# A change to a kernel

A Trainium2 kernel in Tile. Each change is traced through the code before it is run; then its result is given, and at the end why.

## The inputs

The reference program's inputs, by name, type and shape:

~~~text
x: float32 [4, 8, 512, 512]
L0_conv_Wq: float32 [512, 512]
L0_conv_bnq_g: float32 [512]
L0_conv_bnq_b: float32 [512]
L0_conv_bnq_m: float32 [512]
L0_conv_bnq_v: float32 [512]
L0_conv_Wk: float32 [512, 512]
L0_conv_bnk_g: float32 [512]
L0_conv_bnk_b: float32 [512]
L0_conv_bnk_m: float32 [512]
L0_conv_bnk_v: float32 [512]
L0_conv_Wv: float32 [512, 512]
L0_conv_bnv_g: float32 [512]
L0_conv_bnv_b: float32 [512]
L0_conv_bnv_m: float32 [512]
L0_conv_bnv_v: float32 [512]
L0_conv_Wp: float32 [512, 512]
L0_conv_bnp_g: float32 [512]
L0_conv_bnp_b: float32 [512]
L0_conv_bnp_m: float32 [512]
L0_conv_bnp_v: float32 [512]
L0_conv_bias_table: float32 [1023, 8]
L0_conv_gate_scale: float32 [512]
L0_conv_gate_shift: float32 [512]
L1_conv_w: float32 [8, 1, 13, 13]
L2_conv_weight: float32 [8, 8, 3, 3]
L2_conv_bias: float32 [8]
L3_conv_weight: float32 [8, 8, 3, 3]
L3_conv_bias: float32 [8]
~~~

## The kernel

This version passes the check below. Parts that the changes do not touch are left out, as marked.

~~~python
import math
from contextlib import ExitStack
import numpy as np
import concourse.bass as bass
import concourse.tile as tile
from concourse import bass_isa, mybir
from concourse._compat import with_exitstack
from concourse.masks import make_identity
F32 = mybir.dt.float32
BF16 = mybir.dt.bfloat16
F16 = mybir.dt.float16
F32R = mybir.dt.float32r
F8 = mybir.dt.float8e4
AF = mybir.ActivationFunctionType
ALU = mybir.AluOpType
AX = mybir.AxisListType
PSUM = bass.MemoryType.PSUM
P = 128
T, B, N, D, H = 4, 8, 512, 512, 8
DH = D // H
NC = N // P
SQ = 32
G = 4
PAIR = B // G
EPS = 1e-5
MAX_Q = 127.0
ROUND = 12582912.0
K1, R1 = 13, 6
PH, NV = 4, D // 4
# ... lines 30 to 32 left out
SHIFTS = 4
# ... lines 34 to 36 left out
OCT, QUAD = 8, 4
HALF, QP = P // 2, P // 4
W2_N = N // W2_ROWS
N_PREP = W2_N // 2 + 1
N_3 = W2_N // 2 + 1
LAG = 2
HN = N // 2
SPIKE = 2.0**-6
HEADS_HELD = 4
RING = W2_N + 2 * LAG + 5
BN = [f"L0_conv_bn{n}_{s}" for n in "qkvp" for s in "gbmv"]
COLS = BN + ["L0_conv_gate_scale", "L0_conv_gate_shift"]
# ... lines 49 to 63 left out
    def rows(n, first_out, slots):
        into = np.zeros((3, B, 2, n, n, B), np.float32)
        for o in range(n):
            for k in range(2):
                for i, row in enumerate(slots):
                    dy = row + k * n - (o + first_out) + 1
                    if 0 <= dy < 3:
                        into[dy, np.arange(B), k, o, i, np.arange(B)] = 1
        return into.reshape(3 * B, -1)
# ... lines 73 to 75 left out
def network(ctx: ExitStack, tc: tile.TileContext, i: dict, out: bass.AP):
# ... lines 77 to 80 left out
    const = ctx.enter_context(tc.tile_pool(name="const", bufs=1))
    small = ctx.enter_context(tc.tile_pool(name="small", bufs=2))
    block = const.tile([P, P], F32, name="block")
    nc.gpsimd.dma_start(block, i["c128"][:, :P])
    ident = const.tile([P, P], F32, name="ident")
    make_identity(nc, ident)
    n_half = PAIR * N * 2
    avg = const.tile([P, P], F32, name="avg")
    nc.vector.memset(avg, 1.0 / n_half)
    neg_half = const.tile([P, 4 * G], F32, name="neg_half")
# ... lines 91 to 93 left out
    ):
        mean, m2 = stats[:, :, :, 1], stats[:, :, :, 2]
        gs = [P, n_groups]
        buf = small.tile([P, n_groups, n], F32, tag="gbuf", name=f"gbuf_{name}", bufs=1)
        part_sum = small.tile(gs, F32, tag="gsum", name=f"gsum_{name}")
        m = small.tile(gs, F32, tag=f"gmean_{bufs}", name=f"gmean_{name}", bufs=bufs)
        r = small.tile(gs, F32, tag=f"grstd_{bufs}", name=f"grstd_{name}", bufs=bufs)
        masks = mask.unsqueeze(1).to_broadcast([P, n_groups, n]) if mask is not None else None
        def over_partitions(src):
            nc.vector.tensor_reduce(part_sum, src, AX.X, ALU.add)
            if share is not None:
                nc.vector.tensor_scalar_mul(part_sum, part_sum, share)
            yield
            ps = psum.tile(gs, F32, tag="misc", name=f"gps_{name}")
            nc.tensor.matmul(ps, lhsT=weights, rhs=part_sum, start=True, stop=True)
            yield
            return ps
# ... lines 111 to 127 left out
    def group_stats(*args, **kwargs):
        steps = group_steps(*args, **kwargs)
        while True:
            try:
                next(steps)
            except StopIteration as end:
                return end.value
    r1 = const.tile([P, G, T], F32, name="r1")
    mr1 = const.tile([P, G, T], F32, name="mr1")
    band1d = tc.dram_tile([K1_P, W1_OUT * B * SHIFTS * PH], F32, name="band1d")
    w_sum = const.tile([P, B], F32, name="w_sum")
    def norm1(g, psum):
        m, r = group_stats(
            st1[g].rearrange("p t b c k (h z) -> p t (b c k h) z", z=3), T, PAIR * NC * 4, None,
            avg, psum, f"x1_{g}", n_each=D // 4, share=0.5,
        )
        nc.vector.tensor_copy(r1[:, g, :], r)
        nc.vector.tensor_mul(mr1[:, g, :], m, r)
    first = ctx.enter_context(ExitStack())
    shared = first.enter_context(tc.tile_pool(name="shared", bufs=1))
    st1 = [shared.tile([P, T, PAIR, NC, 2, 6], F32, name=f"st1_{g}") for g in range(2)] * 2
# ... lines 149 to 152 left out
    def pool(name, bufs=1, **where):
        return tc.tile_pool(name=name, bufs=bufs, reuse_waits="tile", **where)
    late = ctx.enter_context(pool("late", side="right"))
    c_late = late.tile([P, P + G + 1], F32, name="c_late")
# ... lines 157 to 159 left out
    m2 = late.tile([P, T, G], F32, name="m2")
    r2 = late.tile([P, T, G], F32, name="r2")
    most = late.tile([P, G], F32, name="most")
# ... lines 163 to 167 left out
    with ExitStack() as s:
        ps_1 = s.enter_context(pool("ps_2", space=PSUM))
        st2 = s.enter_context(pool("st2")).tile(
# ... lines 171 to 192 left out
):
    nc = tc.nc
    half_scale = 0.5 / math.sqrt(D)
    def pool(name, bufs=1, **where):
        return s.enter_context(tc.tile_pool(name=name, bufs=bufs, **where))
    ps_mm = pool("ps_mm", 7, space=PSUM)
    ps_1 = pool("ps_1", space=PSUM)
    w_raw = shared.tile([P, 3, NC, D], F32, tag="raw", name="w_raw")
    w_sums = shared.tile([P, 3, 3, 2, HN], F32, tag="sums", name="w_sums")
    eye = shared.tile([K1_P, SHIFTS, M1], F32, name="eye")
    at_w = {"k": 0, "v": 1, "q": 2}
    tables = pool("tables", HEADS_HELD)
    spiking = pool("spiking")
    xqp = pool("xq0")
    x_raw = pool("x_raw", 3)
    wpool = pool("w0")
    c_kv = wpool.tile([P, 2, 2, HN], F32, name="c2_kv")
    c_q = wpool.tile([P, NC], F32, name="c2_q")
    values = wpool.tile([P, 3], F32, name="values")
    nc.vector.memset(values, 1.0)
    nc.vector.memset(values[:, :1], SPIKE)
    c_p = wpool.tile([P, D], F32, name="c2_p")
    wpT = [wpool.tile([P, NC, D], F32R, name=f"wp_{j}") for j in range(2)]
    cols = wpool.tile([P, len(COLS), NC], F32, name="cols")
    a_half = wpool.tile([P, 4, NC], F32, name="a_half")
    c_half = wpool.tile([P, 4, NC], F32, name="c_half")
    xp = pool("x0", 4)
    small0 = pool("s0", 4)
    x1p = pool("x1p", 3)
    state = pool("state")
    work = pool("work")
    def load_weights(n, engine):
        rows = i[f"wT_{n}"].rearrange("(q c a) e -> q a c e", c=NC, a=SQ)
        for q in range(P // SQ):
            engine.dma_start(w_raw[q * SQ : (q + 1) * SQ, at_w[n]], rows[q])
    nc.scalar.dma_start(cols.rearrange("p a b -> p (a b)"), i["cols"])
    bn = cols[:, :16, :].rearrange("p (n s) c -> p n s c", s=4)
    def batch_norms():
        neg_half = wpool.tile([P, 4, NC], F32, name="nh0")
# ... lines 232 to 245 left out
    def as_rows_of(cols, rows):
        n = cols.shape[1]
        ps = ps_1.tile([n, P], F32, tag="misc", name="ps_rows")
        nc.tensor.transpose(ps, cols, ident)
        nc.scalar.copy(rows[:n], ps)
        return rows[:n]
    def along_free(rows, j):
        n = rows.shape[0]
        ps = ps_mm.tile([P, D], F32, tag="mm", name="ps_free")
        for c in range(NC):
            at = NC * j + c
            nc.tensor.matmul(
                ps[:, c * P : (c + 1) * P], lhsT=ident[:n, at : at + 1].to_broadcast([n, P]),
                rhs=rows, start=c == 0, stop=True, skip_group_check=True,
            )
        return ps
    def phases(x):
        return x.rearrange("p (v g) -> p g v", g=PH)
    def scale_weights(n):
        j = "qkvp".index(n)
        scale = along_free(a_rows, j)
        for k in range(NC):
            w = w_raw[:, at_w[n], k, :]
            nc.vector.tensor_mul(w, w, scale)
    def shift_kv():
        for n in "kv":
            ps = along_free(c_rows, "qkv".index(n))
            nc.scalar.mul(c_kv[:, :, at_w[n], :], ps.rearrange("p (o e) -> p o e", o=2), 2.0)
    def w_quarter(i, o):
        return w_raw[:, :, 2 * i : 2 * i + 2, o * HN : (o + 1) * HN]
    w_of = {
        1: w_quarter(0, 0), 2: w_quarter(1, 0), 3: w_quarter(1, 1), 4: w_quarter(0, 1),
        5: w_sums[:, :, 0], 6: w_sums[:, :, 1], 7: w_sums[:, :, 2],
    }
    def sum_weights(first, end):
        cut = slice(first, end)
        b11, b21, b22, b12, t1, t2, t3 = (w_of[n][:, cut] for n in range(1, 8))
        nc.vector.tensor_sub(t3, b22, b12)
        nc.vector.tensor_sub(t1, b12, b11)
        nc.vector.tensor_sub(t2, b22, t1)
        nc.vector.tensor_sub(b12, b21, t2)
    n_h, n_u = N - 1, HN + P
    def split_bias():
        parts = tc.dram_tile([H, 3 * 3 * n_h], BF16, name="bias_parts")
        src = state.tile([3 * H, 2, n_h], F32, tag="h_o", name="bias_table")
        own, same = src[:, 0, :], src[:, 1, :]
        nc.vector.memset(same, 0.0)
        def rows(first):
            return bass.AP(i["table"].tensor, first * N // 2, [[2 * N - 1, H], [1, n_h]])
# ... lines 295 to 301 left out
        part = state.tile([3 * H, 3, n_h], BF16, tag="h_p", name="bias_part")
# ... lines 303 to 306 left out
        for x in range(3):
            nc.scalar.dma_start(
                bass.AP(
                    parts.tensor, parts.offset + x * 3 * n_h, [[9 * n_h, H], [n_h, 3], [1, n_h]]
                ),
                part[x * H : (x + 1) * H],
            )
        return parts
    held = {"x": [], "own": []}
    order = {n: [h for _ in range(B * T // 2) for h in range(H)] for n in held}
    def fetch(kind, n=1):
        first, n_x = (0, 1) if kind == "x" else (1, 2)
        for h in order[kind][:n]:
            table = tables.tile([P, n_x, 3, n_u], BF16, tag=f"t_{kind}", name=f"table_{kind}")
            nc.sync.dma_start(
                table.rearrange("p x z u -> p (x z) u"),
                bass.AP(
                    parts.tensor, parts.offset + (3 * h + first) * 3 * n_h,
                    [[1, P], [n_h, 3 * n_x], [1, n_u]],
                ),
            )
            held[kind].append(table)
        del order[kind][:n]
    def load_out(pool, tag, first, n):
        rows = []
        for k in range(first, first + n):
            rows.append(pool.tile([P, D], F32, tag=tag, name=f"wp32_{k}"))
            nc.scalar.dma_start(rows[-1], i["wT_p"][k * P : (k + 1) * P, :])
        return rows
    def prepare_out():
        wp_rows = load_out(x1p, "x1", 0, 2) + load_out(work, "so", 2, 1)
        gate_scale, gate_shift = cols[:, 16, :], cols[:, 17, :]
        scale_wp = work.tile([P, 2, D], F32, tag="so8", name="scale_wp")
        scale, wp = scale_wp[:, 0, :], scale_wp[:, 1, :]
        nc.scalar.copy(scale, along_free(a_rows, 3))
        shift = ps_1.tile([P, NC], F32, tag="misc", name="shift")
        for k in range(NC):
# ... lines 344 to 359 left out
            )
            nc.scalar.copy(wpT[0][:, k, :], wp)
            nc.vector.tensor_sub(wp, wp, wpT[0][:, k, :].bitcast(F32))
            nc.scalar.copy(wpT[1][:, k, :], wp)
        yield
        c = c_half[:, 3, :]
        nc.vector.tensor_sub(c, shift, bn[:, 3, 2, :])
        nc.vector.tensor_mul(c, c, a_half[:, 3, :])
        nc.vector.scalar_tensor_tensor(c, bn[:, 3, 1, :], 0.5, c, op0=ALU.mult, op1=ALU.add)
        yield
        own = as_rows_of(c, rows[:, 1])
        yield
        nc.scalar.mul(c_p.rearrange("p (g v) -> p g v", g=PH), phases(along_free(own, 0)), 2.0)
    def load_x(b, t, name):
        got = []
        for c in range(NC):
            xt = xp.tile([P, D], F32, tag="x", name=f"{name}_{b}_{t}_{c}")
            nc.sync.dma_start(xt, x_in[t, b, c * P : (c + 1) * P, :])
            got.append(xt)
        return got
    def load_last(b, t):
        tiles = [x_raw.tile([P, 2, N], F32, tag="x", name=f"xr_{b}_{t}_{c}") for c in range(2)]
        got = [tiles[c // 2][:, c % 2, :] for c in range(NC)]
        for c in range(NC):
            nc.sync.dma_start(got[c], x_in[t, b, c * P : (c + 1) * P, :])
        return got
    def load_quarters(b, t):
        xt = xqp.tile([P, N // SQ, P], F32, tag="xq", name=f"xq_{b}_{t}")
        rows = x_in[t, b].rearrange("(j s) (q f) -> q s j f", s=SQ, f=P)
        for q in range(P // SQ):
            nc.sync.dma_start(xt[q * SQ : (q + 1) * SQ], rows[q])
        return xt
    def as_rows(xt):
        flat = xt.rearrange("p j f -> p (j f)")
        return [flat[:, c * D : (c + 1) * D] for c in range(NC)]
    def count(xt, stats, pair):
        for c in range(NC):
            nc.vector.bn_stats(stats[:, pair, c, :], xt[c])
    def norm_of(g, t, stats):
        return group_stats(
            stats.rearrange("p b c (h z) -> p (b c h) z", z=3).unsqueeze(1), 1, PAIR * NC * 2,
            None, avg, ps_1, f"x0_{g}_{t}", bufs=2 * T + 1,
        )
    def new_stats(g, t):
        return small0.tile([P, PAIR, NC, 6], F32, tag="st0", name=f"st0_{g}_{t}")
    def neuron_o(ps, j, t, spikes):
        scale, most = half_scale * 2**t, float(2**t)
        h = h_of["o"][:, j, :]
        v = work.tile([P, N], F32, tag="v", name="v_o", bufs=2)
        if t == 0:
            nc.scalar.mul(v, ps, scale)
        else:
            nc.vector.scalar_tensor_tensor(v, ps, scale, h, op0=ALU.mult, op1=ALU.add)
        nc.vector.tensor_scalar(spikes, v, most, None, op0=ALU.is_ge, saturate=False)
        if t < T - 1:
            nc.vector.scalar_tensor_tensor(h, v, most, v, op0=ALU.is_lt, op1=ALU.mult)
    def new_spikes():
        return {
            "q": spiking.tile([P, NC, 2, N], F8, tag="q", name="q"),
            "v": spiking.tile([P, NC, H, 2, DH], F8, tag="v", name="v"),
            "both": spiking.tile([P, 2, H, 2, DH], F8, tag="both", name="both"),
            "kvb": [],
        }
    def product(kind, cc, x, n, ps, start=False):
        w, x = w_of[n], x[n]
        for kk in range(2):
            if kind == "kv":
                mm = nc.tensor.matmul(
                    ps, lhsT=x[:, kk, cc * P : (cc + 1) * P], rhs=w[:, :2, kk, :],
                    start=start and kk == 0, stop=kk == 1, skip_group_check=True,
                )
        for c in range(2) if kind == "q" else ():
            for kk in range(2):
                mm = nc.tensor.matmul(
                    ps[:, c, :], lhsT=w[:, 2, kk, c * P : (c + 1) * P], rhs=x[:, kk, :],
                    start=start and c == 0 and kk == 0, stop=kk == 1, skip_group_check=True,
                )
        return mm.ins
    def unit(kind, cc, n, got):
        t = steps[n][1]
        two = t % 2
        x = xns[n]
        def new(name):
            return ps_mm.tile([P, 2, HN], F32, tag="mm", name=f"ps_{kind}_{name}")
        def of(half, o):
            if kind == "kv":
                c = 2 * half + cc
                spikes = (
                    got["k"][:, c, o * HN : (o + 1) * HN], got["v"][:, c, 4 * o : 4 * o + 4, two, :]
                )
                return h_of["kv"][:, c, o], c_kv[:, o], spikes
            c = c_q[:, 2 * o : 2 * o + 2].unsqueeze(2).to_broadcast([P, 2, HN])
            cut = slice(half * HN, (half + 1) * HN)
            return h_of["q"][:, o, half], c, got["q"][:, 2 * o : 2 * o + 2, two, cut]
        def evict(ps, half, o):
            h, c, spikes = of(half, o)
            v = work.tile([P, 2, HN], F32, tag="v", name=f"v_{kind}", bufs=2)
            op = nc.vector.scalar_tensor_tensor(
                v, c if t == 0 and half == 0 else h, 0.5, ps, op0=ALU.mult, op1=ALU.add
            )
            potentials.append(op.ins)
            if kind == "kv":
                for own, out in zip(
                    (v[:, 0, :], v[:, 1, :].rearrange("p (h e) -> p h e", e=DH)), spikes
                ):
                    one = values[:, :1].to_broadcast([P, HN])
                    if out.ndim == 3:
                        one = one.rearrange("p (h e) -> p h e", e=DH)
                    nc.vector.scalar_tensor_tensor(
                        out, own, 1.0, one, op0=ALU.is_ge, op1=ALU.mult, saturate=False
                    )
            else:
                nc.vector.scalar_tensor_tensor(
                    spikes, v, 1.0, values[:, 1:].unsqueeze(2).to_broadcast([P, 2, HN]),
                    op0=ALU.is_ge, op1=ALU.mult, saturate=False,
                )
            if t == T - 1:
                return
            nc.vector.scalar_tensor_tensor(h, v, 1.0, v, op0=ALU.is_lt, op1=ALU.mult)
            if kind == "kv":
                nc.gpsimd.tensor_add(h, h, c)
        def mul(ps, n, start=False):
            return product(kind, cc, x, n, ps, start)
        a = new("a")
        yield mul(a, 1, True)
        g = new("g")
        mul(g, 7, True)
        b = new("b")
        seeds.append(nc.scalar.copy(b, a).ins)
        twice = work.tile([P, 2, HN], F32, tag="twice", name="twice")
        nc.scalar.mul(twice, g, 2.0)
        for o in range(2):
            h, c, _ = of(1, o)
            nc.gpsimd.tensor_add(h, c if t == 0 else h, twice)
        yield
        mul(b, 6)
        yield
        e = new("e")
        seeds.append(nc.scalar.copy(e, b).ins)
        mul(a, 2)
        evict(a, 0, 0)
        yield
        mul(b, 5)
        yield
        f = new("f")
        seeds.append(nc.scalar.copy(f, b).ins)
        mul(e, 4)
        evict(f, 1, 1)
        evict(e, 1, 0)
        yield
        mul(b, 3)
        evict(b, 0, 1)
        yield
    def shift_q(n):
        if 0 <= n <= last and steps[n][1] < T - 1:
            for c in range(NC):
                h = h_of["q"][:, c // 2, :, c % 2, :]
                nc.scalar.activation(h, h, AF.Identity, bias=c_q[:, c : c + 1])
    def add_halves(got, t):
        v, two, i16 = got["v"], t % 2, mybir.dt.int16
        nc.vector.tensor_tensor(
            got["both"][:, :, :, two, :].bitcast(i16), v[:, :2, :, two, :].bitcast(i16),
            v[:, 2:, :, two, :].bitcast(i16), op=ALU.add,
        )
    def keys_values(got, t):
        k, v, two = got["k"], got["v"], t % 2
        kv = ps_mm.tile([P, NC, P], F32, tag="mm", name="ps_kv")
# ... lines 527 to 533 left out
        kvb = spiking.tile([P, NC, P], F16, tag="kvb", name="kvb", bufs=2)
        nc.vector.tensor_mul(kvb, kv, block.unsqueeze(1).to_broadcast([P, NC, P]))
        got["kvb"].append(kvb)
    def attend(got, t):
        q = got["q"]
        v, both = got["v"], got["both"]
        spikes = work.tile([P, NC, 2, N], F8, tag="so8", name="so8")
        common, own, final = {}, {}, {}
        def biased(out, src, h, table, start):
            for c in range(2):
                u = P * c
                for z in range(3):
                    nc.tensor.matmul(
                        out, lhsT=src[:, c, h].rearrange("p t e -> p (t e)"),
                        rhs=table[:, z, u : u + HN],
                        start=start and c == 0 and z == 0, stop=c == 1 and z == 2,
                        skip_group_check=True,
                    )
        def shared_part(j):
            common[j] = ps_mm.tile([P, 2, HN], F32, tag="mm", name="ps_x")
            for two in range(2):
                table = held["x"].pop(0)
                biased(common[j][:, two, :], both, 2 * j + two, table[:, 0], two == 0)
            if 2 * j + HEADS_HELD < H:
                fetch("x", 2)
        def seed(h):
            own[h] = ps = ps_mm.tile([P, 2, HN], F32, tag="mm", name="ps_own")
            nc.scalar.copy(
                ps, common[h // 2][:, h % 2, :].unsqueeze(1).to_broadcast([P, 2, HN])
            )
        def own_part(h):
            ps = own[h]
            table = held["own"].pop(0)
            biased(ps[:, 1, :], v[:, 2:], h, table[:, 0], False)
            biased(ps[:, 0, :], v[:, :2], h, table[:, 1], False)
            if h + HEADS_HELD < H:
                fetch("own")
        def move(h):
            j, two = divmod(h, 2)
            if two == 0:
                final[j] = [ps_mm.tile([P, N], F32, tag="mm", name=f"ps_f{a}") for a in range(2)]
            rows = own.pop(h).rearrange("p a n -> p (a n)")
            for a in range(2):
                nc.scalar.copy(
                    final[j][a][two * DH : (two + 1) * DH, :], rows[a * DH : (a + 1) * DH, :]
                )
        def finish(j):
            ps = final.pop(j)
            for a in range(2):
                nc.tensor.matmul(
                    ps[a], lhsT=got["kvb"][a][:, j, :], rhs=q[:, j, a, ::-1], start=False, stop=True,
                    skip_group_check=True,
                )
                neuron_o(ps[a], j, t + a, spikes[:, j, a, :])
# ... lines 588 to 591 left out
        for j in range(NC):
# ... lines 593 to 601 left out
            finish(j)
        return spikes
    def project_out(so, c, xt, b, t):
        dst = x1d[t][b]
        last = D + 2 * R1 - 1
        ps = ps_mm.tile([P, D], F32, tag="mm", name="ps_out")
        late = b == B - 1 and t >= T - 2
        pool_, tag, n_bufs = (x_raw, "sums", 3) if late else (work, "so", 1)
        tokens = pool_.tile([P, NC, P], F32R, tag=tag, name="so", bufs=n_bufs)
        with tc.issue_after(placed[-1]) if placed and not late else ExitStack():
            nc.scalar.copy(tokens, so[:, :, t % 2, ::-1][:, :, c * P : (c + 1) * P])
        for k in range(NC):
            for z in range(2):
                nc.tensor.matmul(
                    ps, lhsT=tokens[:, k, :], rhs=wpT[z][:, k, :],
                    start=k == 0 and z == 0, stop=k == NC - 1 and z == 1,
                )
        h = h_of["p"][:, c, :]
        v = work.tile([P, D], F32, tag="v", name="v_p", bufs=2)
        if x1_last and c < 3:
            x1 = x1_last[0][:, c]
        else:
            x1 = x1p.tile([P, PH, X1_U], F32, tag="x1", name=f"x1s_{b}_{t}_{c}")
        by_phase = phases(xt)
        halves = []
        for z in range(2):
            f, u = (2 * z + R1) % PH, (2 * z + R1) // PH
            two = slice(2 * z, 2 * z + 2)
            halves.append((two, x1[:, f : f + 2, u : u + NV]))
            with tc.issue_after(seeds[-1]):
                op = nc.scalar.copy(halves[z][1], by_phase[:, two, :])
        placed.append(op.ins)
        nc.vector.scalar_tensor_tensor(
            v, c_p if t == 0 else h, 0.5, ps, op0=ALU.mult, op1=ALU.add
        )
        for z, (two, own) in enumerate(halves):
            nc.vector.scalar_tensor_tensor(
                own, v.rearrange("p (g v) -> p g v", g=PH)[:, two, :], 1.0, own,
                op0=ALU.is_ge, op1=ALU.add,
            )
            nc.vector.bn_stats(st1[b // PAIR][:, t, b % PAIR, c, z, :], own)
        if t < T - 1:
            nc.vector.scalar_tensor_tensor(h, v, 1.0, v, op0=ALU.is_lt, op1=ALU.mult)
            nc.gpsimd.tensor_add(h, h, c_p)
        for f in range(PH):
            right = D + R1 + (f - R1 - D) % PH
            for first, end, mirror in ((f, R1, 2 * R1), (right, last + 1, 2 * (last - R1))):
                n = len(range(first, end, PH))
                u, fm, um = first // PH, (mirror - first) % PH, (mirror - first) // PH
                nc.gpsimd.tensor_copy(
                    x1[:, f, u : u + n], x1[:, fm, um - n + 1 : um + 1][:, ::-1]
                )
        flat = x1.rearrange("p f u -> p (f u)")
        at = R1 + c * P
        nc.gpsimd.dma_start(dst[at : at + P, :], flat)
        for n in range(R1):
            if c == 0:
                nc.sync.dma_start(dst[n : n + 1, :], flat[R1 - n : R1 - n + 1, :])
            if c == NC - 1:
                row = P - 1 - R1 + n
                nc.sync.dma_start(dst[X1_R - 1 - n : X1_R - n, :], flat[row : row + 1, :])
    steps = [(b, t) for b in range(B) for t in range(T)]
    last = len(steps) - 1
    norms, xs, xns, due = {}, {}, {}, []
    potentials, seeds, placed, x1_last = [], [], [], []
    def statistics(g, t, pair, xt, later=False):
        key = g, t
        if pair == 0:
            norms[key] = new_stats(g, t)
        count(xt, norms[key], pair)
        if pair == PAIR - 1:
            if later:
                due.append(key)
            else:
                settle(key)
    def settle(key):
        m, r = norm_of(*key, norms[key])
        shift = small.tile([P, 1], F32, tag="shift", name=f"shift_{key[0]}_{key[1]}")
        nc.vector.scalar_tensor_tensor(shift, m, -1.0, r, op0=ALU.mult, op1=ALU.mult)
        norms[key] = shift, r
    small = pool("norms", 2 * T + 1)
    def normalise(n):
        if n <= last:
            b, t = steps[n]
            shift, r = norms[b // PAIR, t]
            if n == 0:
                flat = xs[n].rearrange("p j f -> p (j f)")
                nc.vector.tensor_scalar(flat, flat, r, shift, op0=ALU.mult, op1=ALU.add)
                return
            for xt in as_rows(xs[n]):
                nc.scalar.activation(xt, xt, AF.Identity, bias=shift, scale=r)
    def transpose(n, i):
        if n <= last:
            got = x_raw.tile([P, 2, N], F32, tag="x", name="x_raw")
            for k in range(2):
                at = (2 * i + k) * SQ
                nc.vector.transpose(
                    got[:, k, :].rearrange("p (j s) -> p j s", s=SQ), xs[n][:, :, at : at + SQ]
                )
            xns.setdefault(n, {}).update(
                {(1, 2)[i]: got[:, :, :HN], (7, 4)[i]: got[:, :, HN:]}
            )
            if i == 1:
                del xs[n]
    def sum_x(n, part):
        if n <= last:
            x, eng = xns[n], nc.gpsimd
            if part == 0:
                x[5], x[6], x[3] = (
                    x_raw.tile([P, 2, HN], F32, tag="sums", name=f"x_sum{k}") for k in (1, 2, 4)
                )
                eng.tensor_add(x[5], x[7], x[4])
                eng.tensor_sub(x[7], x[1], x[7])
            else:
                eng.tensor_sub(x[6], x[5], x[1])
                eng.tensor_sub(x[3], x[2], x[6])
    def load(n):
        if n <= last:
            xs[n] = load_quarters(*steps[n])
    def next_group(n):
        g, j = divmod(n + 1, PAIR * T)
        if g + 1 < G:
            t, pair = divmod(j, PAIR)
            statistics(g + 1, t, pair, load_x((g + 1) * PAIR + pair, t, "xs"), later=True)
    def start_layer1():
        band = shared.tile([K1_P, W1_OUT, B, SHIFTS, PH], F32, tag="sums", name="band1")
        nc.sync.dma_start(band.rearrange("p r c s o -> p (r c s o)"), band1d)
        x = shared.tile([K1_P, W1_N, X1_U], F32, tag="raw", name="x1_0_0")
        load_image(nc, x, x1d[0][0])
        bt = shared.tile([K1_P, SHIFTS, M1], F32, name="bt_0_0")
        image_bands(nc, bt, band, 0, r1[:, 0, 0:1], eye)
        return band, eye, x, bt
    h_of = {
        "kv": state.tile([P, NC, 2, 2, HN], F32, tag="h_kv", name="h_kv"),
        "q": state.tile([P, 2, 2, 2, HN], F32, tag="h_q", name="h_q"),
    }
    some = state.tile([1, D], BF16, tag="h_p", name="some")
    nc.vector.memset(some, 1.0)
    for _ in range(7):
        nc.tensor.matmul(
            ps_mm.tile([P, D], F32, tag="mm", name="ps_set"), lhsT=some[:, :P], rhs=some,
            start=True, stop=True,
        )
    normed = batch_norms()
    rows = work.tile([P, 2, P], F32, name="rows")
    a_rows = as_rows_of(a_half.rearrange("p n c -> p (n c)"), rows[:, 0])
    c_rows = as_rows_of(c_half[:, :3, :].rearrange("p n c -> p (n c)"), rows[:, 1])
    with tc.issue_after(normed):
        load(0)
        statistics(0, 0, 0, as_rows(xs[0]))
        statistics(0, 0, 1, load_x(1, 0, "xs"))
        for n in "vkq":
            load_weights(n, nc.sync)
    normalise(0)
    transpose(0, 0)
# ... lines 757 to 762 left out
    def all_units(n):
        for kind, cc in (("kv", 0), ("kv", 1), ("q", 0)):
            if n <= last:
                yield from unit(kind, cc, n, spikes)
            else:
                for _ in range(7):
                    yield
    outs = (3, 6, 10, 13)
    for n in range(last + 3):
        done = n - 2
        if done >= 0:
            b, t = steps[done]
            residual = load_last(b, t) if done == last else load_x(b, t, "xr")
            if done == last:
                x1_last.append(xqp.tile([P, 3, PH, X1_U], F32, tag="xq", name="x1_last"))
            if done % 2 == 0:
                so = attend(spikes, t)
            if done == last - 1:
                head = start_layer1()
        if n <= last:
            if n % 2 == 0:
                spikes = new_spikes()
            spikes["k"] = spiking.tile([P, NC, D], F8, tag="k", name="k")
            g, j = divmod(n, PAIR * T)
            if n > 0:
                load(n + 1)
# ... lines 789 to 797 left out
        if n == 1:
            preparing = prepare_out()
            banding = bands1(tc, i, band1d, w_sum, eye, ps_1, state)
        for slot, op in enumerate(all_units(n)):
            if done >= 0 and slot in outs:
                c = outs.index(slot)
                project_out(so, c, residual[c], b, t)
            if n == 0 and slot == 0:
                first = op
                shift_kv()
            if n == 0 and slot == 3:
                with tc.issue_after(first), tc.issue_after(potentials[0]):
                    load(1)
                    statistics(0, 1, 0, as_rows(xs[1]))
                    statistics(0, 1, 1, load_x(1, 1, "xs"))
# ... lines 813 to 815 left out
            if n == 0 and slot == 7:
                with tc.issue_after(potentials[1]), tc.issue_after(seeds[0]):
                    parts = split_bias()
                    next_group(-1)
# ... lines 820 to 848 left out
        if n == 1:
            for name in "op":
                h_of[name] = state.tile([P, NC, N], F32, tag=f"h_{name}", name=f"h_{name}")
    return head
def bands1(tc, i, band1d, w_sum, eye, psum, state):
# ... lines 854 to 856 left out
    scratch = state.tile([P, 2 * P + B * n_w + PH * n_p + B], F32, tag="h_p", name="bands1")
    at = 0
    def part(n_part, n):
        nonlocal at
        at += n
        return scratch[:n_part, at - n : at]
# ... lines 863 to 876 left out
    rest = band1d.rearrange("p (r m) -> p r m", r=W1_OUT)
    nc.scalar.dma_start(rest, zeros.unsqueeze(1).to_broadcast([K1_P, W1_OUT, P]))
    yield
    ps = psum.tile([n_p, P], F32, tag="misc", name="ps_band")
# ... lines 881 to 894 left out
    ps = psum.tile([P, B], F32, tag="misc", name="ps_sum")
    nc.tensor.matmul(ps, lhsT=zeros[:K1, :], rhs=rows, start=True, stop=True)
    nc.vector.tensor_copy(w_sum, ps)
def load_image(nc, xt, src):
    row, n_half = PH * X1_U, W1_N // 2
    for w0 in (0, n_half):
        nc.sync.dma_start(
            xt[:, w0 : w0 + n_half, :],
            bass.AP(
                src.tensor, src.offset + w0 * W1_OUT * row,
                [[X1_U, K1_P], [W1_OUT * row, n_half], [1, X1_U]],
            ),
        )
def image_bands(nc, bt, band, b, r, eye):
    for z in range(SHIFTS):
        split = [x.rearrange("p (r o) -> p r o", o=PH) for x in (bt[:, z, :], eye[:, z, :])]
        nc.vector.scalar_tensor_tensor(
            split[0], band[:, :, b, z, :], r[:K1_P], split[1], op0=ALU.mult, op1=ALU.add
        )
class Layer1:
# ... lines 915 to 928 left out
    def image(self, g, b, t, off):
# ... lines 930 to 934 left out
        else:
            xt = self.xp.tile([K1_P, W1_N, X1_U], F32, tag="x", name=f"x1_{b}_{t}")
            load_image(nc, xt, self.x1d[t][b])
            bt = self.bp.tile([K1_P, SHIFTS, M1], F32, tag="bt", name=f"bt_{b}_{t}")
            image_bands(nc, bt, self.band, b, self.r1[:, g, t : t + 1], self.eye)
        xo = self.op.tile([P, n_half // N_PS1, N_PS1 * NV], F32, tag="xo", name=f"xo1_{b}_{t}")
        for a in range(n_half // N_PS1):
            ps = self.ps_c.tile([P, N_PS1 * NV], F32, tag="conv", name="ps_conv1")
# ... lines 943 to 974 left out
    def group(self, g):
        nc = self.nc
        n_a = W1_N // 2 // N_PS1
        self.ends[g] = [
            self.bp.tile([P, T, PAIR, n_a], F32, tag=name, name=f"{name}_{g}") for name in ("hi", "lo")
        ]
        for b in range(g * PAIR, (g + 1) * PAIR):
            off = self.bp.tile([P, T], F32, tag="off", name=f"off_{b}")
# ... lines 983 to 1016 left out
def weights23(tc, i, pool, early, ps_1, ident, inside):
    nc = tc.nc
    def col(name, n=1):
        return pool.tile([P, n], F32, name=name)
# ... lines 1021 to 1023 left out
    into = early["x"].tile([P, 2, D], F32, tag="x", name="into2")
    into2 = into.rearrange("p n d -> p (n d)")[:n_taps, :n2]
    nc.scalar.dma_start(into2, i["c24"][:, :n2])
    parts = early["y"].tile([P, 2, D], F32, tag="y", name="parts")
# ... lines 1028 to 1038 left out
    def banded(into, taps, n, band, name):
        size, n_c = n * B, taps.shape[1]
        for k in range(2):
            ps = ps_1.tile([P, n, n_c], F32, tag="misc", name=f"ps_{name}")
# ... lines 1043 to 1054 left out
    band3 = pool.tile([P, 2, 4, QP], F32, name="band3")
    banded(into3, w3, QUAD, band3, "band3")
    w["band3"] = band3[:, :, :3, :]
    w["sum3"] = pool.tile([P, 2, QP], F32, name="sum3")
# ... lines 1059 to 1061 left out
    wall = early["y"].tile([P, 2, D], F32, tag="y", name="wall")
# ... lines 1063 to 1071 left out
    w["band2"] = band2 = pool.tile([P, 3, 3, HALF], BF16, name="band2")
    banded(into2, w2, OCT, band2, "band2")
    nc.vector.tensor_scalar_mul(band2[:, 2], band2[:, 0], inside)
    w["xq"] = [pool.tile([P, 2, PH + 2, NV], BF16, name=f"xq_{j}") for j in range(3)]
    for xq in w["xq"]:
        nc.gpsimd.memset(xq, 0.0)
    w["st3"] = [pool.tile([P, W2_N, 6], F32, name=f"st3_{j}") for j in range(2)]
    w["sums"] = [pool.tile([P, 2, W2_N], F32, name=f"sums_{j}") for j in range(2)]
# ... lines 1080 to 1085 left out
):
# ... lines 1087 to 1090 left out
    wpool = s.enter_context(pool("w2", 2))
    one = wpool.tile([P, 1], F32, name="most_1")
    nc.vector.tensor_reduce(one, most, AX.X, ALU.max)
    ps = ps_1.tile([1, P], F32, tag="misc", name="ps_most")
    nc.tensor.transpose(ps, one, ident)
    top = wpool.tile([1, 1], F32, name="top")
# ... lines 1097 to 1099 left out
    ones = wpool.tile([1, P], F32, name="ones_1")
    nc.vector.memset(ones, 1.0)
    ps = ps_1.tile([P, 1], F32, tag="misc", name="ps_top")
    nc.tensor.matmul(ps, lhsT=ones, rhs=top, start=True, stop=True)
    sx = wpool.tile([P, 1], F32, name="sx")
# ... lines 1105 to 1107 left out
    for mine, src in ((w["m"], m2), (w["r"], r2)):
        own = wpool.tile([P, T, G], F32, tag="own", name="own")
# ... lines 1110 to 1115 left out
    x3 = s.enter_context(pool("x3")).tile([P, RING, PH + 2, NV], F32, name="x3")
    free, slots, edged = list(range(RING)), {}, set()
    ahead, ready = {}, {}
    def rows_of(t, row, n, n_p):
        src = x2d[t]
        return bass.AP(
            src.tensor, src.offset + row * B * D, [[D, n_p], [W2_ROWS * B * D, n], [1, D]]
        )
    def load(t, p):
        ahead[t, p] = xt = early["x"].tile([P, 2, D], F32, tag="x", name=f"x2_{t}_{p}")
        first = 2 * p * W2_ROWS
        if p in (0, N_PREP - 1):
            nc.gpsimd.memset(xt[QP:HALF, 0, :], 0.0)
        if p == N_PREP - 1:
            nc.sync.dma_start(xt[HALF - B : HALF, :1, :], rows_of(t, first - 1, 1, B))
            return
        for a in range(2):
            end = (a + 1) * HALF
            nc.sync.dma_start(
                xt[a * HALF : end - B, :, :], rows_of(t, first + a * OCT, 2, HALF - B)
            )
            j = 1 if p == 0 and a == 0 else 0
            nc.sync.dma_start(
                xt[end - B : end, j:, :],
                rows_of(t, first + a * OCT - 1 + j * W2_ROWS, 2 - j, B),
            )
    def part_of(p):
        return (slice(QP, HALF), slice(0, 1)) if p == N_PREP - 1 else (slice(0, P), slice(0, 2))
    def tiles_apart(t, p):
        tiles = part_of(p)[1]
        return [slice(j, j + 1) for j in range(2)] if (t, p) == (0, 0) else [tiles]
    def normalise(t, p):
        own = part_of(p)[0]
        x = ahead.pop((t, p))
        y = early["y"].tile([P, 2, D], F32, tag="y", name="y2")
        for j in tiles_apart(t, p):
            op = nc.scalar.activation(
                y[own, j, :], x[own, j, :], AF.Identity, bias=w["mr"][own, t : t + 1],
                scale=w["r"][own, t : t + 1],
            )
        if p < N_PREP - 1:
            for a in range(2):
                end = (a + 1) * HALF
                nc.scalar.dma_start(
                    x[end - B : end, :, :],
                    rows_of(t, 2 * p * W2_ROWS + (a + 1) * OCT - 1, 2, B),
                )
        ready[t, p] = x, y
        return op.ins
    def quantise(t, p):
        x, y = ready[t, p]
        own, n = part_of(p)
# ... lines 1168 to 1179 left out
    def per(t):
        return 4 if t == 0 else 2
    def token(weights, at):
        ps = ps_1.tile([P, 1], F32, tag="misc", name="token")
        own = weights[at:, :]
        nc.tensor.matmul(
            ps[: P - at, :], lhsT=own, rhs=own[:, :1], start=True, stop=True,
            tile_position=(at, 0),
        )
    def products2(ps, t, k, dx, last):
        halves = [slice(a * HALF, (a + 1) * HALF) for a in range(2)]
        for a, half in enumerate(halves):
# ... lines 1192 to 1204 left out
    def layer2(t, p):
        for k in (2 * p, 2 * p + 1) if p < N_PREP - 1 else (W2_N,):
            if k < W2_N:
                open2[k] = ps_2.tile([P, D], F32, tag="conv2", name="ps_conv2")
# ... lines 1209 to 1222 left out
    def evict2(t, k, ps):
        x = ready[t, k // 2][0][:, k % 2, :]
        slots[t, k] = free.pop(0)
        own = x3[:, slots[t, k], :, :]
# ... lines 1227 to 1234 left out
        if summed:
            square = wpool.tile([P, D], BF16, tag="square", name="square")
# ... lines 1237 to 1244 left out
    def norm3(t):
# ... lines 1246 to 1263 left out
        zero = wpool.tile([P, 1], F32, tag="zero", name="zero")
        pad = wpool.tile([P, PH + 2, NV], F32, tag="pad", name="pad")
        band = wpool.tile([P, 2, 3, QP], F32, tag="band", name="band_t")
        const = wpool.tile([P, 1], F32, tag="const", name="const")
        def padding(m):
            nc.vector.tensor_sub(zero, m, w["b2"])
            nc.gpsimd.tensor_copy(
                pad.rearrange("p g v -> p (g v)"), zero.to_broadcast([P, (PH + 2) * NV])
            )
# ... lines 1273 to 1278 left out
        scaled = wpool.tile([P, 1], F32, tag="scaled", name="scaled")
# ... lines 1280 to 1282 left out
        ps = ps_1.tile([P, 1], F32, tag="misc", name="ps_const")
# ... lines 1284 to 1292 left out
    def banks3(i):
        got, first_low = [], QUAD * (N_3 - 2) + 2
        if i < N_3 - 1:
            first = QUAD * (i - 1) + 2
            got.append([(q, c) for c, q in enumerate(range(first, first + QUAD)) if q >= -1])
        k = N_3 - 2 + i
        got.append([(QUAD * k + c, c) for c in range(QUAD) if QUAD * k + c >= first_low])
        return got
    def quad_of(t, q):
        k, g = divmod(q, QUAD)
        if 0 <= k < W2_N:
            return x3[g * QP : (g + 1) * QP, slots[t, k]], g
        return norms[t][3][g * QP : (g + 1) * QP], g
    def edge(t, i):
        zero = norms[t][0]
        for quads in banks3(i):
            for q, _ in quads:
                for k in (q // QUAD, (q + 1) // QUAD):
                    if 0 <= k < W2_N and (t, k) not in edged:
                        edged.add((t, k))
                        flat = x3[:, slots[t, k]].rearrange("p g v -> p (g v)")
                        n = (PH + 2) * NV
                        nc.gpsimd.tensor_copy(flat[:, 0 : n : n - 1], zero.to_broadcast([P, 2]))
# ... lines 1316 to 1318 left out
        for ps, quads in zip(banks, banks3(i)):
# ... lines 1320 to 1330 left out
    def layer3(n):
        t, i = divmod(n, N_3)
        if n < T * N_3:
# ... lines 1334 to 1336 left out
            open3[n] = [
                space.tile([P, D], F32, tag=tag, name=f"ps_{tag}") for _ in banks3(i)
# ... lines 1339 to 1349 left out
    def evict3(t, i, banks):
        const = norms[t][2]
        for ps, quads in zip(banks, banks3(i)):
            o = early["o"].tile([P, D], F32, tag="o", name="o3")
# ... lines 1354 to 1398 left out
def kernel(**inputs):
# ... lines 1400 to 1404 left out
    arrays = {
# ... lines 1406 to 1412 left out
        "b2": np.tile(a["L2_conv_bias"], W2_ROWS)[:, None],
        "b3": np.tile(a["L3_conv_bias"], W2_ROWS)[:, None],
# ... lines 1415 to 1420 left out
    aps = {
        k: nc.dram_tensor(f"in_{k}", v.shape, F32, kind="ExternalInput").ap()
        for k, v in arrays.items()
    }
    out = nc.dram_tensor("out_0", (T, B, N, D), F32, kind="ExternalOutput").ap()
# ... lines 1426 to 1430 left out
~~~

## The check

Each version is built for the chip and then run in the instruction-level simulator with its race detector on. The run must end, and the outputs must be finite and agree with the reference within bounds. A version can fail by a data race, a semaphore race, a deadlock, NaN or inf, wrong values, a read of memory that it has not written, or a refusal by the build. The simulator fills memory that was never written with NaN and refuses most reads of bytes that still belong to an earlier tile. Tile gives a tile its slot at its first write; tiles of one tag take their slots in the order in which the code first writes them, while other ready work may be reordered; a deadlock over slots is found when the kernel is built.

## Change 1, to the kernel above

~~~diff
--- before.py
+++ after.py
@@ -206,12 +206,12 @@
     xqp = pool("xq0")
     x_raw = pool("x_raw", 3)
     wpool = pool("w0")
-    c_kv = wpool.tile([P, 2, 2, HN], F32, name="c2_kv")
+    c_kv = wpool.tile([P, 2, HN], F32, name="c_kv")
+    c_step = wpool.tile([3 * SQ, 2, HN], BF16, name="c_step")
+    share = wpool.tile([3 * SQ, P], BF16, name="share")
+    nc.vector.memset(share, 1.0 / SQ)
     c_q = wpool.tile([P, NC], F32, name="c2_q")
-    values = wpool.tile([P, 3], F32, name="values")
-    nc.vector.memset(values, 1.0)
-    nc.vector.memset(values[:, :1], SPIKE)
-    c_p = wpool.tile([P, D], F32, name="c2_p")
+    c_p = wpool.tile([P, D], F32, name="c_p")
     wpT = [wpool.tile([P, NC, D], F32R, name=f"wp_{j}") for j in range(2)]
     cols = wpool.tile([P, len(COLS), NC], F32, name="cols")
     a_half = wpool.tile([P, 4, NC], F32, name="a_half")
@@ -268,9 +268,18 @@
             w = w_raw[:, at_w[n], k, :]
             nc.vector.tensor_mul(w, w, scale)
     def shift_kv():
+        rest = state.tile([3 * SQ, 2, HN], F32, tag="h_o", name="c_rest")
         for n in "kv":
-            ps = along_free(c_rows, "qkv".index(n))
-            nc.scalar.mul(c_kv[:, :, at_w[n], :], ps.rearrange("p (o e) -> p o e", o=2), 2.0)
+            ps = along_free(c_rows, "qkv".index(n)).rearrange("p (o e) -> p o e", o=2)
+            nc.scalar.copy(c_kv[:, at_w[n], :], ps[:, 0])
+            nc.vector.tensor_sub(
+                rest[:, at_w[n], :], ps[: 3 * SQ, 1], c_kv[: 3 * SQ, at_w[n], :]
+            )
+        for z in range(3):
+            for q in [slice(0, 3 * SQ)] if z == 0 else [slice(r * SQ, (r + 1) * SQ) for r in range(z, 3)]:
+                nc.gpsimd.tensor_copy(c_step[q], rest[q])
+                if z < 2:
+                    nc.gpsimd.tensor_sub(rest[q], rest[q], c_step[q])
     def w_quarter(i, o):
         return w_raw[:, :, 2 * i : 2 * i + 2, o * HN : (o + 1) * HN]
     w_of = {
@@ -312,13 +321,13 @@
                 part[x * H : (x + 1) * H],
             )
         return parts
-    held = {"x": [], "own": []}
+    held, fetched = {"x": [], "own": []}, []
     order = {n: [h for _ in range(B * T // 2) for h in range(H)] for n in held}
     def fetch(kind, n=1):
         first, n_x = (0, 1) if kind == "x" else (1, 2)
         for h in order[kind][:n]:
             table = tables.tile([P, n_x, 3, n_u], BF16, tag=f"t_{kind}", name=f"table_{kind}")
-            nc.sync.dma_start(
+            op = nc.sync.dma_start(
                 table.rearrange("p x z u -> p (x z) u"),
                 bass.AP(
                     parts.tensor, parts.offset + (3 * h + first) * 3 * n_h,
@@ -326,6 +335,7 @@
                 ),
             )
             held[kind].append(table)
+            fetched.append(op.ins)
         del order[kind][:n]
     def load_out(pool, tag, first, n):
         rows = []
@@ -369,7 +379,7 @@
         yield
         own = as_rows_of(c, rows[:, 1])
         yield
-        nc.scalar.mul(c_p.rearrange("p (g v) -> p g v", g=PH), phases(along_free(own, 0)), 2.0)
+        nc.scalar.copy(c_p.rearrange("p (g v) -> p g v", g=PH), phases(along_free(own, 0)))
     def load_x(b, t, name):
         got = []
         for c in range(NC):
@@ -447,50 +457,51 @@
                 spikes = (
                     got["k"][:, c, o * HN : (o + 1) * HN], got["v"][:, c, 4 * o : 4 * o + 4, two, :]
                 )
-                return h_of["kv"][:, c, o], c_kv[:, o], spikes
+                return h_of["kv"][:, c, o], None, spikes
             c = c_q[:, 2 * o : 2 * o + 2].unsqueeze(2).to_broadcast([P, 2, HN])
             cut = slice(half * HN, (half + 1) * HN)
             return h_of["q"][:, o, half], c, got["q"][:, 2 * o : 2 * o + 2, two, cut]
         def evict(ps, half, o):
             h, c, spikes = of(half, o)
+            if t > 0:
+                c = h
+            elif half == 1:
+                c = twice[0] if kind == "kv" else h
             v = work.tile([P, 2, HN], F32, tag="v", name=f"v_{kind}", bufs=2)
-            op = nc.vector.scalar_tensor_tensor(
-                v, c if t == 0 and half == 0 else h, 0.5, ps, op0=ALU.mult, op1=ALU.add
-            )
+            if c is None:
+                op = nc.vector.tensor_copy(v, ps)
+            else:
+                op = nc.vector.scalar_tensor_tensor(v, c, 0.5, ps, op0=ALU.mult, op1=ALU.add)
             potentials.append(op.ins)
             if kind == "kv":
                 for own, out in zip(
                     (v[:, 0, :], v[:, 1, :].rearrange("p (h e) -> p h e", e=DH)), spikes
                 ):
-                    one = values[:, :1].to_broadcast([P, HN])
-                    if out.ndim == 3:
-                        one = one.rearrange("p (h e) -> p h e", e=DH)
-                    nc.vector.scalar_tensor_tensor(
-                        out, own, 1.0, one, op0=ALU.is_ge, op1=ALU.mult, saturate=False
+                    op = nc.vector.tensor_scalar(
+                        out, own, 1.0, SPIKE, op0=ALU.is_ge, op1=ALU.mult, saturate=False
                     )
             else:
-                nc.vector.scalar_tensor_tensor(
-                    spikes, v, 1.0, values[:, 1:].unsqueeze(2).to_broadcast([P, 2, HN]),
-                    op0=ALU.is_ge, op1=ALU.mult, saturate=False,
-                )
-            if t == T - 1:
-                return
-            nc.vector.scalar_tensor_tensor(h, v, 1.0, v, op0=ALU.is_lt, op1=ALU.mult)
-            if kind == "kv":
-                nc.gpsimd.tensor_add(h, h, c)
+                op = nc.vector.tensor_scalar(
+                    spikes, v, 1.0, None, op0=ALU.is_ge, saturate=False
+                )
+            if t < T - 1:
+                nc.vector.scalar_tensor_tensor(h, v, 1.0, v, op0=ALU.is_lt, op1=ALU.mult)
         def mul(ps, n, start=False):
             return product(kind, cc, x, n, ps, start)
+        twice = []
         a = new("a")
-        yield mul(a, 1, True)
+        if kind == "kv":
+            nc.scalar.copy(a, c_kv)
+        yield mul(a, 1, kind == "q")
         g = new("g")
         mul(g, 7, True)
         b = new("b")
         seeds.append(nc.scalar.copy(b, a).ins)
-        twice = work.tile([P, 2, HN], F32, tag="twice", name="twice")
-        nc.scalar.mul(twice, g, 2.0)
-        for o in range(2):
+        twice.append(work.tile([P, 2, HN], F32, tag="twice", name="twice"))
+        nc.scalar.mul(twice[0], g, 2.0)
+        for o in range(2) if t > 0 or kind == "q" else ():
             h, c, _ = of(1, o)
-            nc.gpsimd.tensor_add(h, c if t == 0 else h, twice)
+            nc.gpsimd.tensor_add(h, c if t == 0 else h, twice[0])
         yield
         mul(b, 6)
         yield
@@ -500,6 +511,10 @@
         evict(a, 0, 0)
         yield
         mul(b, 5)
+        if kind == "kv":
+            nc.tensor.matmul(
+                b, lhsT=share, rhs=c_step, start=False, stop=True, skip_group_check=True
+            )
         yield
         f = new("f")
         seeds.append(nc.scalar.copy(f, b).ins)
@@ -610,14 +625,14 @@
         tokens = pool_.tile([P, NC, P], F32R, tag=tag, name="so", bufs=n_bufs)
         with tc.issue_after(placed[-1]) if placed and not late else ExitStack():
             nc.scalar.copy(tokens, so[:, :, t % 2, ::-1][:, :, c * P : (c + 1) * P])
+        nc.scalar.copy(ps, c_p)
         for k in range(NC):
             for z in range(2):
                 nc.tensor.matmul(
                     ps, lhsT=tokens[:, k, :], rhs=wpT[z][:, k, :],
-                    start=k == 0 and z == 0, stop=k == NC - 1 and z == 1,
+                    start=False, stop=k == NC - 1 and z == 1, skip_group_check=True,
                 )
         h = h_of["p"][:, c, :]
-        v = work.tile([P, D], F32, tag="v", name="v_p", bufs=2)
         if x1_last and c < 3:
             x1 = x1_last[0][:, c]
         else:
@@ -631,9 +646,11 @@
             with tc.issue_after(seeds[-1]):
                 op = nc.scalar.copy(halves[z][1], by_phase[:, two, :])
         placed.append(op.ins)
-        nc.vector.scalar_tensor_tensor(
-            v, c_p if t == 0 else h, 0.5, ps, op0=ALU.mult, op1=ALU.add
-        )
+        v = work.tile([P, D], F32, tag="v", name="v_p", bufs=2)
+        if t == 0:
+            nc.vector.tensor_copy(v, ps)
+        else:
+            nc.vector.scalar_tensor_tensor(v, h, 0.5, ps, op0=ALU.mult, op1=ALU.add)
         for z, (two, own) in enumerate(halves):
             nc.vector.scalar_tensor_tensor(
                 own, v.rearrange("p (g v) -> p g v", g=PH)[:, two, :], 1.0, own,
@@ -642,7 +659,6 @@
             nc.vector.bn_stats(st1[b // PAIR][:, t, b % PAIR, c, z, :], own)
         if t < T - 1:
             nc.vector.scalar_tensor_tensor(h, v, 1.0, v, op0=ALU.is_lt, op1=ALU.mult)
-            nc.gpsimd.tensor_add(h, h, c_p)
         for f in range(PH):
             right = D + R1 + (f - R1 - D) % PH
             for first, end, mirror in ((f, R1, 2 * R1), (right, last + 1, 2 * (last - R1))):
@@ -705,7 +721,7 @@
                 del xs[n]
     def sum_x(n, part):
         if n <= last:
-            x, eng = xns[n], nc.gpsimd
+            x, eng = xns[n], nc.vector
             if part == 0:
                 x[5], x[6], x[3] = (
                     x_raw.tile([P, 2, HN], F32, tag="sums", name=f"x_sum{k}") for k in (1, 2, 4)
@@ -785,7 +801,8 @@
             spikes["k"] = spiking.tile([P, NC, D], F8, tag="k", name="k")
             g, j = divmod(n, PAIR * T)
             if n > 0:
-                load(n + 1)
+                with tc.issue_after(fetched[-1]) if n % 2 == 0 else ExitStack():
+                    load(n + 1)
             if j == 2 and g > 0:
                 norm1(g - 1, ps_1)
             if g == 0 and 0 < n < T - 1:
~~~

### Trace

1. The diff, in order.
 - `c_kv` shrinks from [P, 2, 2, HN] to [P, 2, HN]. `c_step` [96, 2, HN] BF16 and `share` [96, P] BF16 are added, and `values` is removed.
 - `shift_kv` takes `rest` from `state` tag "h_o", writes `c_kv` from the o=0 half, and writes `c_step` in three BF16 pieces.
 - `fetched` records the table DMAs. `c_p` loses its factor 2.
 - `unit`: the kv operand c becomes None, `evict` picks its own operand, and thresholds become `tensor_scalar`. `nc.scalar.copy(a, c_kv)` comes before the first product, and a `share`/`c_step` matmul is added on `b`.
 - `project_out`: `c_p` is seeded into `ps`, no matmul starts the group, the `v` tile is taken later, and the gpsimd add of `c_p` goes.
 - `sum_x` moves to VectorE. `load(n + 1)` gets `issue_after(fetched[-1])` on even n.

2. Space. `c_kv` goes from 4096 to 2048 bytes per partition. `c_step` adds 1024, `share` adds 256, and `values` gives back its few bytes. The `w0` pool shrinks. `rest` needs 2048 bytes in tag "h_o", which also holds `h_o` [P, NC, N] at 8192 bytes, so that slot does not grow.

3. `c_step` arithmetic. For z=0 the slice is 0:96, so `c_step` = bf16(rest) and `rest` loses it. For z=1 the slices are 32:64 and 64:96, each replaced by the next piece, with `rest` reduced again. For z=2 only 64:96 is replaced. Rows 0:32 hold the high piece, 32:64 the middle and 64:96 the low. `share` is 1/32, a power of two, and each group has 32 equal rows because `along_free` broadcasts one row to all partitions. The K=96, M=128, 512-column product therefore gives c(o=1) − c(o=0) on every partition. Both operands are BF16 and the output is one bank.

4. Engines and memories in `shift_kv`. `tensor_sub(rest[...], ps[: 3 * SQ, 1], c_kv[...])` has one PSUM input on VectorE; the Trainium skill (PSUM) allows at most one. The gpsimd copies and subtractions use only SBUF, on partitions 0:96, 32:64 and 64:96. These are legal.

5. Does the sum in `unit` carry the right shift into each quarter? For kv: a = c0 + P1. b copies a, then adds P6. e copies b, so e holds c0. a adds P2 and is evicted as (0, 0) with c0. b adds P5 and the step, so it holds c1. f copies it and is evicted as (1, 1). e adds P4 and is evicted as (1, 0) with c0. b adds P3 and is evicted as (0, 1) with c1. All four match the index o that `of` uses.

6. State across t. The old code kept h = v·(v<1) + 2·shift and used 0.5·h. The new h lacks the shift and ps has it, so the potential is equal. At t=0, half 1 of kv uses `twice[0]` with 0.5, giving g. For t>0, `h` has had `twice[0]` added. For q at t=0, half 0 uses `c_q` and half 1 uses the `h` just formed from `c` and `twice[0]`. `twice` is filled before the first `evict`. At t=0 kv half 0, c is None and a plain copy serves. The algebra holds.

7. Are the written-bits set where `a` is seeded? The seven setup matmuls write [P, D] with start=True, one per `ps_mm` buffer. `along_free` starts on column block 0 and its three others then overwrite and set bits, so the whole bank ends with bits set. `product` for q clears on c=0 and sets both halves. By the Trainium skill (PSUM), ScalarE writes leave the bits alone and a matmul without start adds where they are set. The seed would be kept on these banks. `keys_values` is partly left out, so its bank use is not judged.

8. Who writes the bytes of `c_kv` before `nc.scalar.copy(a, c_kv)` reads them? The only printed writer is `nc.scalar.copy(c_kv[:, at_w[n], :], ps[:, 0])` in `shift_kv`. Its printed call is inside the loop: `if n == 0 and slot == 0: first = op; shift_kv()`.
 The loop is `for slot, op in enumerate(all_units(n))`, and `all_units` yields from the generator `unit("kv", 0, 0, spikes)`. To produce slot 0, Python must run `unit` up to its first yield, which is `yield mul(a, 1, kind == "q")`. Before that yield stand `a = new("a")` and `if kind == "kv": nc.scalar.copy(a, c_kv)`. At n=0 the trace order is therefore: copy of `c_kv` into `a`, two matmuls onto `a`, first yield, loop body, and only then `shift_kv()` writing `c_kv`.

9. Was this order harmless before? The old `unit` first read `c_kv` through `of` in the half-1 `gpsimd.tensor_add` operands, after `yield mul(a, 1, True)`, when slot 0's body had already run. The old order depended on the first yield standing ahead of any use. The new read has crossed that yield, and no hunk moves the `shift_kv` call. The diff does not alter the omitted lines before the loop.

10. Could scheduling repair it? Dependencies are tracked from the traced order. The later write of `c_kv` is a write after a read, so it must follow the read. The copy cannot pick up `shift_kv`'s values. `c_kv` has no earlier write at all, so its first access is a read of memory nobody has written. If it were allowed through, NaN in `a` would pass to `b`, `e`, `f` and every kv quarter of n=0, cc=0.

11. `c_step` and `share`: `share` is set by memset at setup, and in `unit` `c_step` is used only after `mul(b, 5)`, several yields past slot 0. These reads are ordered after their writes. `c_rest` and later `bias_table` take tag "h_o" in the order slot 0, slot 7, with the gpsimd reads finished between them.

12. `project_out`: it first runs at n=2. `prepare_out` starts at n=1 and its last printed statement writes `c_p`; the lines that drive it are left out. `ps` is [P, D] and so is `c_p`, both in (g v) order like the old use. Dropping the gpsimd add of `c_p` matches seeding it each t. The moved `v` tile is written just after it is taken.

13. `fetched[-1]`: the first guarded use is n=2. `attend` for done=0 runs earlier in the same trip, and `shared_part` calls `fetch("x", 2)` while 2·j + 4 < 8, so the list should not be empty. The edge points from a later sync DMA to an earlier one, so no cycle appears. `sum_x` on VectorE uses FP32 SBUF operands and writes before its readers.

14. Weighing: the decisive fault is the read of `c_kv` in the first kv unit ahead of its only writer, certain on every schedule and met almost at the start. The likely report is a read of never-written memory; NaN spreading from the same read is the alternative form. Other places closed or rest on omitted lines. The forecast is a failure by an unwritten read.

Verdict before the run: it reads memory that it has not written, or goes out of bounds (chance of passing: 4 in 100).

### Result

The version read memory that it had not written, or went out of bounds.

~~~text
RuntimeError: Attempt to read data for sbuf tensor c_kv_143 (id: 18) accessed memory that's uninitialized
~~~

## Trying a fix

Step 8 found it: `c_kv_143` in the message is the tile `c_kv`, read by `nc.scalar.copy(a, c_kv)` before slot 0 calls `shift_kv()`. The repair traces its writer ahead of `all_units(0)`; `c_rows` is already formed there, and the seed stays.

~~~diff
--- before.py
+++ after.py
@@ -784,4 +784,5 @@
                 for _ in range(7):
                     yield
+    shift_kv()
     outs = (3, 6, 10, 13)
     for n in range(last + 3):
@@ -822,5 +823,4 @@
             if n == 0 and slot == 0:
                 first = op
-                shift_kv()
             if n == 0 and slot == 3:
                 with tc.issue_after(first), tc.issue_after(potentials[0]):
~~~

Both halves of `c_kv` are now written before the first seed reads them, and `c_step` is also ready. No tile is added. `c_rest` still precedes `bias_table` in tag "h_o", and two `ps_mm` tiles move ahead of `a`. The remaining risk is a fault hidden so far: the accumulations without a start in `project_out`, the bounds on values, or slot order against left-out lines. A pass is more likely than not. Chance of passing: 74 in 100.

The patched version passed the check.

The run confirms that tracing `shift_kv()` ahead of `all_units(0)` cures the fault in the simulator; the patched version was not run on a chip. The seed and the rest of change 1 stay. Given up is the old place of the shift work, traced behind the first product of the first kv unit. The printed code shows another place: before `normalise(0)`, since `c_rows` is formed above it.

## Why change 1 failed

Two rules decide it. Python runs a generator up to its first yield before the loop body sees that slot. Tile takes dependencies from the traced order, so a write traced later cannot supply an earlier read.

A chip would be harmed too (not run). The code gives `a`, in the first kv unit, whatever bytes SBUF held in place of the shift.

In the passing kernel the first use came after `yield mul(a, 1, True)`.

The trace in hindsight. Step 8 decided it, by running the generator to its first yield; steps 9 and 10 hold too, on the old safety and on why scheduling could not rescue the read. The patched version passes with the seeds in PSUM, the `share` and `c_step` product, the moved `sum_x` and the `issue_after(fetched[-1])` edge unchanged. What steps 7, 12 and 13 left resting on omitted lines is thus settled by the run as a whole for the simulator, not for a chip. The trace named no second fault, and none appeared.

To carry over. When a change moves the first read of a tile inside a generator ahead of its first yield, check that the write is traced ahead of that read, either before the generator is first advanced or inside it above the read, and not only in the loop body that consumes that yield.
